# A change to a kernel

A Trainium2 kernel in Tile for eight cores. Each change is traced through the code before it is run; then its result is given, and at the end why.

## The inputs

From the reference program:

~~~python
kernel_name = 'mk_macaron_d1_jaxref_r8_ecfd3b'
~~~

The reference program's inputs, by name, type and shape, before any split over the cores:

~~~text
L0_attn_x: bfloat16 [8, 256, 128]
L0_attn_Wq: bfloat16 [512, 128]
L0_attn_Wk: bfloat16 [512, 128]
L0_attn_Wv: bfloat16 [1024, 128]
L0_attn_Wg: bfloat16 [1024, 128]
L0_attn_Wo: bfloat16 [128, 1024]
L0_attn_gn_weight: bfloat16 [1024]
L0_attn_gn_bias: bfloat16 [1024]
L0_ffn_ln1_g: bfloat16 [128]
L0_ffn_ln1_b: bfloat16 [128]
L0_ffn_w_qkv: bfloat16 [128, 384]
L0_ffn_b_qkv: bfloat16 [384]
L0_ffn_w_o: bfloat16 [128, 128]
L0_ffn_b_o: bfloat16 [128]
L0_ffn_ln2_g: bfloat16 [128]
L0_ffn_ln2_b: bfloat16 [128]
L0_ffn_gate_w: bfloat16 [128, 8]
L0_ffn_gate_b: bfloat16 [8]
L0_ffn_W1: bfloat16 [8, 128, 512]
L0_ffn_b1: bfloat16 [8, 512]
L0_ffn_W2: bfloat16 [8, 512, 128]
L0_ffn_b2: bfloat16 [8, 128]
~~~

## The kernel

This version passes the check below.

~~~python
import numpy as np
import ml_dtypes
import concourse.bass as bass
import concourse.tile as tile
from concourse import mybir
F32 = mybir.dt.float32
BF = mybir.dt.bfloat16
I32 = mybir.dt.int32
AF = mybir.ActivationFunctionType
ALU = mybir.AluOpType
AX = mybir.AxisListType
EPS = 1e-5
LIMIT = 60.0
SC = 8.0 ** -0.5
CF = 0.25
KB = 1.0 / (128.0 * CF)
MESH = ("core_a", "core_b", "hbm")
def input_shard_spec():
    return {"L0_attn_x": (MESH, None, None)}
def _tables():
    p = np.arange(128)
    t = np.arange(256, dtype=np.float64)
    inv = 1.0 / 10000.0 ** ((p % 32) * 2 / 64.0)
    ang = t[None, :] * inv[:, None]
    sgn = np.where(p % 64 < 32, -1.0, 1.0)[:, None]
    tab = np.zeros((128, 4, 2, 2, 256))
    for ot in range(4):
        h = ot * 2 + p // 64
        s = np.log2(1.0 - 2.0 ** (-5.0 - h))
        gq = 2.0 ** (t[None, :] * s[:, None]) / 8.0
        gk = 2.0 ** (-t[None, :] * s[:, None])
        tab[:, ot, 0, 0] = np.cos(ang) * gq
        tab[:, ot, 0, 1] = np.sin(ang) * gq * sgn
        tab[:, ot, 1, 0] = np.cos(ang) * gk
        tab[:, ot, 1, 1] = np.sin(ang) * gk * sgn
    return tab.reshape(128, -1).astype(np.float32).astype(ml_dtypes.bfloat16)
def kernel(tc, ins, outs):
    nc = tc.nc
    out = outs[0]
    I = {k.replace("L0_", ""): v for k, v in ins.items()}
    with tc.sbuf_pool(name="w", bufs=1) as W, tc.sbuf_pool(name="act", bufs=1) as P, \
            tc.sbuf_pool(name="rot", bufs=3) as R2, \
            tc.psum_pool(name="pa", bufs=2) as PA, tc.psum_pool(name="pb", bufs=4) as PB:
        cnt = [0]
        def pa(dt=F32):
            cnt[0] += 1
            return PA.tile([128, 1024], dt, tag="A", name=f"pa{cnt[0]}")
        def pb(dt=F32, n=512):
            cnt[0] += 1
            return PB.tile([128, n], dt, tag="B", name=f"pb{cnt[0]}")
        def sb(shape, dt, name):
            cnt[0] += 1
            return P.tile(shape, dt, name=f"{name}_{cnt[0]}")
        def wt(shape, dt, name):
            return W.tile(shape, dt, name=name)
        body(nc, tc, I, W, R2, pa, pb, sb, wt)
        x3 = body.x3
        every = W.tile([128, 8, 256], BF, name="every")
        with tc.collective(replica_groups=[list(range(8))], shared_outs=[every[:]], sems=1) as cc:
            (recv,) = cc.sems
            cc.remote_dma_broadcast_einops(every[:], x3[:], remote_sem=recv, repeat="R p f -> S p R f")
            cc.wait_inc(recv, 16, acquire=[every[:]])
        ov = out[:, :, :].rearrange("r (p a) d -> p r a d", a=2)
        nc.sync.dma_start(out=ov, in_=every[:].rearrange("p r (a d) -> p r a d", a=2))
def body(nc, tc, I, W, R2, pa, pb, sb, wt):
    V, S, G, T = nc.vector, nc.scalar, nc.gpsimd, nc.tensor
    with tc.manual_schedule():
        S.preload_act_table_set("natural_log_exp_and_others")
        tab_d = nc.inline_tensor(_tables(), name="tab_d")
        x0 = wt([128, 2, 128], BF, "x0")
        nc.sync.dma_start(out=x0[:], in_=I["attn_x"][0].rearrange("(p a) d -> p a d", a=2))
        vb = wt([128, 8], BF, "vb")
        vg = wt([8, 2, 128], BF, "vg")
        def vload(eng, c0, name, n=1):
            eng.dma_start(out=vb[:, c0:c0 + n], in_=I[name].rearrange("(c p) -> p c", p=128),
                          allow_slow_non_contiguous=True)
        vload(nc.sync, 0, "ffn_ln1_g")
        vload(nc.sync, 1, "ffn_ln1_b")
        wqkv = wt([128, 384], BF, "wqkv")
        nc.sync.dma_start(out=wqkv[:], in_=I["ffn_w_qkv"][:, :])
        vload(nc.sync, 2, "ffn_b_qkv", 3)
        w1 = wt([128, 8, 512], BF, "w1")
        w2 = wt([128, 8, 4, 128], BF, "w2")
        def wload(dst, name, e, pat, **kw):
            nc.sync.dma_start(out=dst[:, e], in_=I[name][e].rearrange(pat, **kw))
        vload(nc.sync, 5, "ffn_ln2_g")
        vload(nc.sync, 6, "ffn_ln2_b")
        wo_f = wt([128, 128], BF, "wo_f")
        nc.sync.dma_start(out=wo_f[:], in_=I["ffn_w_o"][:, :])
        woTf = wt([128, 128], BF, "woTf")
        nc.sync.dma_start_transpose(out=woTf[:], in_=I["ffn_w_o"][:, :])
        vload(nc.sync, 7, "ffn_b_o")
        b1b = wt([128, 8, 512], BF, "b1b")
        def b1load(e):
            nc.sync.dma_start(out=b1b[:, e, :].rearrange("p e f -> p (e f)"),
                              in_=I["ffn_b1"][e].rearrange("e f -> (e f)").rearrange("(o n) -> o n", o=1)
                              .to_broadcast([128, 2048]))
        wload(w1, "ffn_W1", slice(0, 4), "e d f -> d e f")
        b1load(slice(0, 4))
        gw_b = wt([128, 8], BF, "gw_b")
        nc.sync.dma_start(out=gw_b[:], in_=I["ffn_gate_w"][:, :])
        gb_bc = wt([128, 8], BF, "gb_bc")
        nc.sync.dma_start(out=gb_bc[:], in_=I["ffn_gate_b"].rearrange("(o d) -> o d", o=1).to_broadcast([128, 8]))
        b2r = wt([8, 128], BF, "b2r")
        nc.sync.dma_start(out=b2r[:], in_=I["ffn_b2"][:, :])
        wload(w1, "ffn_W1", slice(4, 8), "e d f -> d e f")
        b1load(slice(4, 8))
        wload(w2, "ffn_W2", slice(0, 4), "e (p j) d -> p e j d", j=4)
        wload(w2, "ffn_W2", slice(4, 8), "e (p j) d -> p e j d", j=4)
        nv = wt([128, 8, 128], BF, "nv")
        nc.sync.dma_start(out=nv[:], in_=I["attn_Wv"].rearrange("(a p) i -> p a i", p=128))
        wqT = wt([128, 2, 2, 512], BF, "wqT")
        nc.sync.dma_start_transpose(out=wqT[:, 0, 0, :], in_=I["attn_Wq"][:, :])
        nc.sync.dma_start_transpose(out=wqT[:, 1, 0, :], in_=I["attn_Wk"][:, :])
        wgT = wt([128, 1024], BF, "wgT")
        nc.sync.dma_start_transpose(out=wgT[:], in_=I["attn_Wg"][:, :])
        tab = wt([128, 4, 2, 2, 256], BF, "tab")
        nc.sync.dma_start(out=tab[:].rearrange("p a b c t -> p (a b c t)"), in_=tab_d[:, :])
        woT = wt([128, 8, 128], BF, "woT")
        nc.sync.dma_start_transpose(out=woT[:], in_=I["attn_Wo"][:, :])
        nc.sync.dma_start(out=vg[:, 0, :], in_=I["attn_gn_weight"].rearrange("(a b) -> a b", b=128))
        nc.sync.dma_start(out=vg[:, 1, :], in_=I["attn_gn_bias"].rearrange("(a b) -> a b", b=128))
        ones = wt([128, 128], BF, "ones")
        m16 = wt([128, 16], BF, "m16")
        ident = wt([128, 128], BF, "ident")
        epsc = wt([128, 2], F32, "epsc")
        warm = wt([128, 512], BF, "warm")
        M16 = wt([128, 16, 128], BF, "M16")
        cen = wt([128, 128], BF, "cen")
        identf = wt([128, 128], F32, "identf")
        cmask = wt([128, 128], BF, "cmask")
        sel = wt([128, 8, 128], BF, "sel")
        ebig = wt([128, 8, 128], BF, "ebig")
        v9s = [wt([128, 2, 16, 9], BF, f"v9_{i}") for i in range(2)]
        safes = [wt([128, 2, 128], BF, f"safe{i}") for i in range(2)]
        V.memset(ones[:], 1.0)
        G.affine_select(out=m16[:], in_=ones[:, 0:16], pattern=[[-8, 16]], compare_op=ALU.is_ge, fill=0.0, base=0,
                        channel_multiplier=1)
        G.affine_select(out=m16[:], in_=m16[:], pattern=[[8, 16]], compare_op=ALU.is_ge, fill=0.0, base=7,
                        channel_multiplier=-1)
        G.affine_select(out=ident[:], in_=ones[:], pattern=[[-1, 128]], compare_op=ALU.is_equal, fill=0.0, base=0,
                        channel_multiplier=1)
        V.memset(epsc[:, 0:1], EPS)
        V.memset(epsc[:, 1:2], EPS * EPS)
        V.memset(warm[:], 0.0)
        for i in range(2):
            h8 = slice(8 * i, 8 * i + 8)
            V.tensor_copy(M16[:, h8, :], m16[:, h8].unsqueeze(2).to_broadcast([128, 8, 128]))
        def heat(n):
            wp = pb()
            for _ in range(n):
                T.matmul(wp[:], lhsT=warm[:, 0:128], rhs=warm[:], start=True, stop=True)
        heat(7)
        vc = wt([128, 7], F32, "vc")
        def col(i):
            return vc[:, i:i + 1]
        def early_pool():
            G.memset(v9s[0][:], 1.0)
            G.tensor_copy(identf[:], ident[:])
            G.tensor_scalar_add(cen[:], ident[:], -1.0 / 128)
            G.tensor_copy(vc[:, 5:7], vb[:, 5:7])
            G.tensor_scalar_mul(bkb[:], vb[:, 6:7], KB)
            G.tensor_scalar(LC[:], cen[:], col(5), bkb[:], ALU.mult, ALU.add)
            for i, c in enumerate((4, 6, 7)):
                G.tensor_copy(cb_[:, i, :], vb[:, c:c + 1].to_broadcast([128, 128]))
            G.memset(safes[0][:], 0.0)
        def gate_pool():
            G.tensor_scalar_mul(gwg[:], gw_b[:], col(5))
        def late_pool():
            G.memset(safes[1][:], 0.0)
            G.memset(v9s[1][:], 1.0)
            G.memset(ebig[:], 0.0)
            G.memset(ebig[:].rearrange("p h c -> p (h c)")[:, 0:1024:129], 1.0 / 128)
            G.affine_select(out=sel[:], in_=ones[:].unsqueeze(1).to_broadcast([128, 8, 128]),
                            pattern=[[-1, 8], [0, 128]], compare_op=ALU.is_equal, fill=0.0, base=0,
                            channel_multiplier=1)
            G.affine_select(out=cmask[:], in_=ones[:], pattern=[[1, 128]], compare_op=ALU.is_ge, fill=0.0, base=0,
                            channel_multiplier=-1)
        w1a = wt([128, 8, 512], BF, "w1a")
        LC = wt([128, 128], BF, "LC")
        bkb = wt([128, 1], F32, "bkb")
        gwg = wt([128, 8], F32, "gwg")
        bobs = wt([128, 264], F32, "bobs")
        bobc, bob, gbb = bobs[:, 0:128], bobs[:, 128:256], bobs[:, 256:264]
        woc = wt([128, 128], BF, "woc")
        cb_ = wt([128, 3, 128], BF, "colb")
        def prep_w1(e, eng=None):
            ps = pb()
            T.matmul(ps[:], lhsT=LC[:], rhs=w1[:, e, :], start=True, stop=True)
            V.scalar_tensor_tensor(w1a[:, e, :], b1b[:, e, :], KB, ps[:], ALU.mult, ALU.add)
        def prep_woc():
            ps = pb()
            T.matmul(ps[:, 0:128], lhsT=woTf[:], rhs=cen[:], start=True, stop=True)
            S.copy(woc[:], ps[:, 0:128])
        def prep_small():
            ps = pb()
            T.matmul(ps[:, 0:128], lhsT=cb_[:, 0, :], rhs=woc[:], start=True, stop=False)
            T.matmul(ps[:, 0:128], lhsT=cb_[:, 2, :], rhs=cen[:], start=False, stop=True)
            T.matmul(ps[:, 128:256], lhsT=cb_[:, 0, :], rhs=wo_f[:], start=True, stop=False)
            T.matmul(ps[:, 128:256], lhsT=cb_[:, 2, :], rhs=ident[:], start=False, stop=True)
            T.matmul(ps[:, 256:264], lhsT=cb_[:, 1, :], rhs=gw_b[:], start=True, stop=False)
            T.matmul(ps[:, 256:264], lhsT=ident[:], rhs=gb_bc[:], start=False, stop=True)
            V.tensor_copy(bobs[:], ps[:, 0:264])
        wvT = wt([128, 8, 128], BF, "wvT")
        wow = wt([128, 8, 128], BF, "wow")
        wob = wt([128, 8, 128], BF, "wob")
        gnc = wt([128, 2, 8], F32, "gnc")
        def prep_rot():
            for w in range(2):
                o = wqT[:, w, 0, :].rearrange("p (b s i) -> p b s i", s=2, i=32)
                r = wqT[:, w, 1, :].rearrange("p (b s i) -> p b s i", s=2, i=32)
                for s in range(2):
                    G.tensor_copy(r[:, :, s, :], o[:, :, 1 - s, :])
        def prep_wv(half):
            ps = pb()
            for h in range(4):
                T.matmul(ps[:, 128 * h:128 * h + 128], lhsT=nv[:, 4 * half + h, :], rhs=cen[:], start=True, stop=True)
            V.tensor_copy(wvT[:, 4 * half:4 * half + 4, :].rearrange("p a b -> p (a b)"), ps[:])
        def prep_wo():
            ps = pb(BF, 1024)
            for i in range(2):
                T.transpose(ps[:, 8 * i:8 * i + 8], vg[:, i, :], ident[0:8, 0:8])
            V.tensor_copy(gnc[:].rearrange("p a b -> p (a b)"), ps[:, 0:16])
            for dst, i in ((wow, 0), (wob, 1)):
                G.tensor_tensor(out=dst[:], in0=woT[:], in1=gnc[:, i, :].unsqueeze(2).to_broadcast([128, 8, 128]),
                                op=ALU.mult)
        def stats(xt, mv, a):
            st = sb([128, 6], F32, "st")
            V.bn_stats(out=st[:], in_=xt[:, a, :])
            V.bn_aggr(out=mv[:, a, :], in_=st[:])
        def rstd(dst, src, scale=1.0, bias=None):
            l = sb([128, src.shape[-1]], F32, "l")
            S.activation(l[:], src, AF.Ln, bias=epsc[:, 0:1] if bias is None else bias, scale=scale)
            S.activation(dst, l[:], AF.Exp, scale=-0.5)
        def ffn(xin, n, fills, last):
            fills = dict(fills)
            def fill(k):
                for f in fills.get(k, ()):
                    f()
            q_ = lambda a: slice(128 * a, 128 * a + 128)
            mv = sb([128, 2, 2], F32, "mv")
            r2 = sb([128, 2], F32, "r2")
            r1 = sb([128, 2], F32, "r1")
            h = sb([128, 2, 128], BF, "h")
            hT = sb([128, 256], BF, "hT")
            hp = [pb(BF, 1024) for _ in range(2)]
            qs = sb([128, 256], BF, "qs")
            kT = sb([128, 256], BF, "kT")
            q16 = sb([128, 2, 16, 128], BF, "q16")
            xp = sb([128, 2, 128], F32, "xp")
            v9 = v9s[n]
            if n == 1:
                heat(7)
            for a in range(2):
                stats(xin, mv, a)
                rstd(r2[:, a:a + 1], mv[:, a, 1:2], 1.0 + EPS, epsc[:, 1:2])
            rstd(r1[:], mv[:, :, 1])
            for a in range(2):
                V.tensor_scalar(h[:, a, :], xin[:, a, :], mv[:, a, 0:1], r2[:, a:a + 1], ALU.subtract, ALU.mult)
                T.transpose(hp[a][:, 0:128], h[:, a, :], ident[:])
            if n == 0:
                V.tensor_copy(vc[:, 0:5], vb[:, 0:5])
            def mask_q(a, g, eng=V):
                eng.tensor_tensor(out=q16[:, a, 4 * g:4 * g + 4, :], in0=M16[:, 4 * g:4 * g + 4, :],
                                  in1=qs[:, q_(a)].unsqueeze(1).to_broadcast([128, 4, 128]), op=ALU.mult)
            V.tensor_scalar(hT[:, q_(0)], hp[0][:, 0:128], col(0), col(1), ALU.mult, ALU.add)
            S.activation(hT[:, q_(1)], hp[1][:, 0:128], AF.Identity, bias=col(1), scale=col(0))
            qp = [pb(), pb()]
            kp = pa()
            vp = pa()
            for a in range(2):
                T.matmul(qp[a][:, 0:128], lhsT=wqkv[:, 0:128], rhs=hT[:, q_(a)], start=True, stop=True)
                T.matmul(kp[:, 512 * a:512 * a + 128], lhsT=wqkv[:, 128:256], rhs=hT[:, q_(a)], start=True, stop=True)
            for a in range(2):
                T.matmul(vp[:, 512 * a:512 * a + 128], lhsT=hT[:, q_(a)], rhs=wqkv[:, 256:384], start=True, stop=True)
            for a in range(2):
                V.tensor_scalar(xp[:, a, :], xin[:, a, :], mv[:, a, 0:1], r1[:, a:a + 1], ALU.subtract, ALU.mult)
                if a == 0:
                    V.tensor_scalar_add(qs[:, 0:128], qp[0][:, 0:128], col(2))
                    mask_q(0, 0)
                    mask_q(0, 1)
            S.copy(kT[:, 0:128], kp[:, 0:128])
            S.copy(kT[:, 128:256], kp[:, 512:640])
            S.activation(qs[:, 128:256], qp[1][:, 0:128], AF.Identity, bias=col(2))
            for a in range(2):
                S.copy(v9[:, a, :, 0:8], vp[:, 512 * a:512 * a + 128].rearrange("p (h d) -> p h d", d=8))
            fill(6)
            for g in range(4):
                mask_q(1, g, G)
            PT = sb([128, 2, 2, 16, 128], BF, "PT")
            on = sb([128, 2, 128], BF, "on")
            safe = safes[n]
            fl = sb([128, 1], I32, "fl")
            xpc = sb([128, 2, 128], F32, "xpc")
            bx = sb([128, 2, 128], F32, "bx")
            sps = {}
            def sc(c):
                a, hg, kt = c // 4, (c // 2) % 2, c % 2
                sps[c] = sp = pa()
                for i in range(2):
                    g = 2 * hg + i
                    T.matmul(sp[:, 512 * i:512 * i + 512], lhsT=kT[:, q_(kt)],
                             rhs=q16[:, a, 4 * g:4 * g + 4, :].rearrange("p h q -> p (h q)"), start=True, stop=True)
            def ex(c):
                a, hg, kt = c // 4, (c // 2) % 2, c % 2
                S.activation(PT[:, kt, a, 8 * hg:8 * hg + 8, :].rearrange("p h q -> p (h q)"), sps[c][:], AF.Exp,
                             scale=SC)
            avs = {}
            def av(a, hg):
                if hg == 0:
                    avs[a] = pb()
                v = avs[a][:, 0:144].rearrange("p (h c) -> p h c", c=9)
                for i in range(8 * hg, 8 * hg + 8):
                    for kt in range(2):
                        T.matmul(v[:, i, :], lhsT=PT[:, kt, a, i, :], rhs=v9[:, kt, i, :], start=(kt == 0),
                                 stop=(kt == 1))
                hs = slice(8 * hg, 8 * hg + 8)
                rc = R2.tile([128, 8], F32, name="rcf")
                V.reciprocal(rc[:], v[:, hs, 8])
                V.tensor_tensor(out=on[:, a, 64 * hg:64 * hg + 64].rearrange("p (h c) -> p h c", c=8),
                                in0=v[:, hs, 0:8], in1=rc[:].unsqueeze(2).to_broadcast([128, 8, 8]), op=ALU.mult)
            def select(a, hs):
                V.copy_predicated(on[:, a, hs], fl[:, 0:1].to_broadcast([128, hs.stop - hs.start]), safe[:, a, hs])
            def bound():
                aq = sb([128, 2], F32, "aq")
                V.tensor_reduce(out=aq[:, 0:1], in_=qs[:], axis=AX.X, op=ALU.max, apply_absolute_value=True)
                V.tensor_reduce(out=aq[:, 1:2], in_=kT[:], axis=AX.X, op=ALU.max, apply_absolute_value=True)
                pr = sb([128, 128], BF, "pr")
                V.tensor_scalar(pr[:], ones[:], aq[:, 0:1], aq[:, 1:2], ALU.mult, ALU.mult)
                bp = pb()
                T.matmul(bp[:, 0:16], lhsT=pr[:], rhs=m16[:], start=True, stop=True)
                bm = sb([128, 1], F32, "bm")
                V.tensor_reduce(out=bm[:], in_=bp[:, 0:16], axis=AX.X, op=ALU.max)
                V.tensor_scalar(fl[:], bm[:], LIMIT / SC, None, ALU.is_gt)
            def fallback():
                rv = nc.values_load(fl[0:1, 0:1], min_val=0, max_val=1)
                with tc.If(rv != 0):
                    with tc.For_i(0, 16) as hd:
                        sp = pb()
                        tp = pb(BF, 1024)
                        for a in range(2):
                            T.matmul(sp[:, 0:256], lhsT=q16[:, a, bass.ds(hd, 1), :].rearrange("p h q -> p (h q)"),
                                     rhs=kT[:], start=True, stop=True)
                            nm = R2.tile([128, 1], F32, name="nm")
                            V.tensor_reduce(out=nm[:], in_=sp[:, 0:256], axis=AX.X, op=ALU.max, negate=True)
                            V.tensor_scalar_mul(nm[:], nm[:], SC)
                            pe = R2.tile([128, 256], BF, name="pe")
                            S.activation(pe[:], sp[:, 0:256], AF.Exp, bias=nm[:], scale=SC)
                            for kt in range(2):
                                T.transpose(tp[:, q_(kt)], pe[:, q_(kt)], ident[:])
                            pt = R2.tile([128, 256], BF, name="pts")
                            V.tensor_copy(pt[:], tp[:, 0:256])
                            avp = sp[:, 256:265]
                            for kt in range(2):
                                T.matmul(avp, lhsT=pt[:, q_(kt)],
                                         rhs=v9[:, kt, bass.ds(hd, 1), :].rearrange("p h c -> p (h c)"),
                                         start=(kt == 0), stop=(kt == 1))
                            rc = R2.tile([128, 1], F32, name="rc")
                            V.reciprocal(rc[:], sp[:, 264:265])
                            V.tensor_scalar_mul(safe[:, a, bass.ds(hd * 8, 8)], sp[:, 256:264], rc[:])
            oT = sb([128, 256], BF, "oT")
            yT, hf, hb = {}, {}, {}
            def o_T(a):
                op = pb(BF, 1024)
                T.transpose(op[:, 0:128], on[:, a, :], ident[:])
                V.tensor_copy(oT[:, q_(a)], op[:, 0:128])
            def y_0(a):
                yT[a] = pb()
                T.matmul(yT[a][:, 0:128], lhsT=xpc[:, a, :], rhs=identf[:], start=True, stop=False)
            def y_T(a):
                T.matmul(yT[a][:, 0:128], lhsT=woc[:], rhs=oT[:, q_(a)], start=False, stop=True)
            sy = {}
            def sq(a):
                sy[a] = sb([128, 128], BF, "sqy")
                S.activation(sy[a][:], yT[a][:, 0:128], AF.Square)
            def sumsq(a):
                T.matmul(yT[a][:, 128:256], lhsT=ones[:], rhs=sy[a][:], start=True, stop=True)
            rb = {}
            def rs(a):
                rb[a] = sb([128, 128], F32, "rb")
                rstd(rb[a][:], yT[a][:, 128:256], 1.0 / 128)
            def hh(a):
                hf[a] = sb([128, 128], F32, "hf")
                V.tensor_tensor(out=hf[a][:], in0=yT[a][:, 0:128], in1=rb[a][:], op=ALU.mult)
                hb[a] = sb([128, 128], BF, "hb")
                V.tensor_scalar_add(hb[a][:], hf[a][:], CF)
            lp, ew, acc = {}, {}, sb([128, 2, 128], F32, "acc")
            def gate_mm(a):
                lp[a] = pb()
                T.matmul(lp[a][:, 256:264], lhsT=hf[a][:], rhs=gwg[:], start=True, stop=True)
            gt, ge = {}, {}
            def gate1(a):
                gt[a] = sb([128, 16], F32, "lg")
                V.tensor_tensor(out=gt[a][:, 0:8], in0=lp[a][:, 256:264], in1=gbb, op=ALU.add)
                V.max(out=gt[a][:, 8:16], in_=gt[a][:, 0:8])
                sh = sb([128, 10], F32, "sh")
                G.tensor_scalar(sh[:], gt[a][:, 0:10], gt[a][:, 8:9], None, ALU.subtract)
                ge[a] = sb([128, 10], F32, "eg")
                S.activation(ge[a][:], sh[:], AF.Exp)
            def gate2(a):
                em = sb([128, 8], F32, "em")
                mk = sb([128, 8], F32, "mk")
                G.tensor_scalar(mk[:], gt[a][:, 0:8], gt[a][:, 9:10], None, ALU.is_ge)
                G.tensor_tensor(out=em[:], in0=mk[:], in1=ge[a][:, 0:8], op=ALU.mult)
                den = sb([128, 1], F32, "den")
                V.tensor_scalar(den[:], ge[a][:, 9:10], 2.0, 2.0, ALU.mult, ALU.add)
                rd = sb([128, 1], F32, "rd")
                V.reciprocal(rd[:], den[:])
                ew[a] = sb([128, 8], F32, "ew")
                V.tensor_scalar_mul(ew[a][:], em[:], rd[:])
            ewT = {}
            def base1(a):
                T.transpose(lp[a][0:8, 128:256], ew[a][:], identf[:])
                ewT[a] = sb([8, 128], BF, "ewT")
                V.tensor_scalar_mul(ewT[a][:], lp[a][0:8, 128:256], 2.0)
            def base2(a):
                T.matmul(lp[a][:, 0:128], lhsT=oT[:, q_(a)], rhs=wo_f[:], start=True, stop=False)
                T.matmul(lp[a][:, 0:128], lhsT=ewT[a][:], rhs=b2r[:], start=False, stop=True)
                V.scalar_tensor_tensor(acc[:, a, :], lp[a][:, 0:128], 0.5, bx[:, a, :], ALU.mult, ALU.add)
            up, hid, dn = {}, {}, {}
            def up_(a, u):
                up[a, u] = p = pa()
                for i in range(2):
                    for j in range(4):
                        T.matmul(p[:, 512 * i + 128 * j:512 * i + 128 * j + 128],
                                 lhsT=w1a[:, 2 * u + i, :].rearrange("p (c j) -> p j c", j=4)[:, j, :], rhs=hb[a][:],
                                 start=True, stop=True)
                hid[a, u] = R2.tile([128, 2, 512], BF, name="hid")
            def act(a, u, split=False):
                hflat = hid[a, u][:].rearrange("p e f -> p (e f)")
                if split:
                    S.activation(hid[a, u][:, 0, :], up[a, u][:, 0:512], AF.Relu)
                    V.tensor_scalar_max(hid[a, u][:, 1, :], up[a, u][:, 512:1024], 0.0)
                else:
                    S.activation(hflat, up[a, u][:], AF.Relu)
            def dn_(a, u):
                dn[a, u] = p = pb()
                for i in range(2):
                    for j in range(4):
                        T.matmul(p[:, q_(i)], lhsT=hid[a, u][:, i, 128 * j:128 * j + 128], rhs=w2[:, 2 * u + i, j, :],
                                 start=(j == 0), stop=(j == 3))
            res = acc if not last else wt([128, 256], BF, "mine")
            def comb(a, u):
                for i in range(2):
                    e = 2 * u + i
                    dst = acc[:, a, :]
                    if last and e == 7:
                        dst = res[:, q_(a)]
                    V.scalar_tensor_tensor(dst, dn[a, u][:, q_(i)], ew[a][:, e:e + 1], acc[:, a, :], ALU.mult, ALU.add)
            sc(0)
            ex(0)
            mask_q(0, 2)
            mask_q(0, 3)
            sc(1)
            ex(1)
            fill(0)
            sc(2)
            ex(2)
            bound()
            sc(3)
            ex(3)
            av(0, 0)
            sc(4)
            ex(4)
            fill(1)
            for a in range(2):
                G.tensor_tensor(out=xpc[:, a, :], in0=xp[:, a, :], in1=bobc, op=ALU.add)
            fallback()
            sc(5)
            av(0, 1)
            select(0, slice(0, 128))
            ex(5)
            sc(6)
            ex(6)
            y_0(0)
            o_T(0)
            fill(2)
            sc(7)
            y_T(0)
            sq(0)
            ex(7)
            sumsq(0)
            rs(0)
            G.tensor_tensor(out=bx[:], in0=xp[:], in1=bob.unsqueeze(1).to_broadcast([128, 2, 128]), op=ALU.add)
            G.tensor_scalar_mul(bx[:], bx[:], 0.5)
            G.tensor_tensor(out=bx[:], in0=bx[:], in1=xin[:], op=ALU.add)
            av(1, 0)
            select(1, slice(0, 64))
            fill(3)
            hh(0)
            up_(0, 0)
            av(1, 1)
            select(1, slice(64, 128))
            act(0, 0)
            y_0(1)
            up_(0, 1)
            o_T(1)
            gate_mm(0)
            y_T(1)
            gate1(0)
            dn_(0, 0)
            act(0, 1)
            sq(1)
            sumsq(1)
            gate2(0)
            fill(5)
            rs(1)
            up_(0, 2)
            base1(0)
            act(0, 2)
            hh(1)
            dn_(0, 1)
            base2(0)
            up_(0, 3)
            comb(0, 0)
            gate_mm(1)
            act(0, 3)
            gate1(1)
            comb(0, 1)
            dn_(0, 2)
            up_(1, 0)
            gate2(1)
            act(1, 0)
            comb(0, 2)
            dn_(0, 3)
            base1(1)
            up_(1, 1)
            act(1, 1, True)
            comb(0, 3)
            base2(1)
            dn_(1, 0)
            fill(4)
            up_(1, 2)
            act(1, 2, True)
            comb(1, 0)
            dn_(1, 1)
            up_(1, 3)
            act(1, 3, True)
            comb(1, 1)
            dn_(1, 2)
            dn_(1, 3)
            comb(1, 2)
            comb(1, 3)
            return res
        rt = {}
        def ret_ln(x1, a):
            if not rt:
                rt["h"] = sb([128, 2, 128], BF, "rh")
                rt["hT"] = sb([128, 256], BF, "rhT")
                rt["mv"] = sb([128, 2, 2], F32, "rmv")
                rt["rr"] = sb([128, 2], F32, "rrr")
            h, hT, mv, rr = rt["h"], rt["hT"], rt["mv"], rt["rr"]
            hp = pb(BF, 1024)
            stats(x1, mv, a)
            rstd(rr[:, a:a + 1], mv[:, a, 1:2])
            V.tensor_scalar(h[:, a, :], x1[:, a, :], mv[:, a, 0:1], rr[:, a:a + 1], ALU.subtract, ALU.mult)
            T.transpose(hp[:, 0:128], h[:, a, :], ident[:])
            V.tensor_copy(hT[:, a:256:2], hp[:, 0:128])
        def retention(x1, pre):
            heat(8)
            for a in range(2):
                ret_ln(x1, a)
            hT = rt["hT"]
            qk = sb([128, 4, 2, 256], BF, "qk")
            vt = sb([128, 2, 8, 128], BF, "vt")
            sg = sb([128, 8, 256], BF, "sg")
            ST = sb([128, 8, 3, 128], BF, "ST")
            sqo = sb([128, 8, 256], BF, "sqo")
            og = sb([128, 8, 256], BF, "og")
            u = sb([128, 8, 256], BF, "u")
            tmps, rps, sps = {}, {}, {}
            def rotm(ot, w):
                rps[ot, w] = ps = pb()
                for c in range(2):
                    T.matmul(ps[:, 256 * c:256 * c + 256], lhsT=wqT[:, w, c, 128 * ot:128 * ot + 128], rhs=hT[:],
                             start=True, stop=True)
            def rotv(ot, w):
                if w == 0:
                    tmps[ot] = R2.tile([128, 2, 2, 256], BF, name="rtmp")
                V.tensor_tensor(out=tmps[ot][:, w], in0=rps[ot, w][:].rearrange("p (c t) -> p c t", c=2),
                                in1=tab[:, ot, w], op=ALU.mult)
            def rota(ot, eng=G):
                eng.tensor_tensor(out=qk[:, ot], in0=tmps[ot][:, :, 0, :], in1=tmps[ot][:, :, 1, :], op=ALU.add)
            def gate(i):
                ps = pb()
                for k in range(2):
                    T.matmul(ps[:, 256 * k:256 * k + 256], lhsT=wgT[:, 256 * i + 128 * k:256 * i + 128 * k + 128],
                             rhs=hT[:], start=True, stop=True)
                S.activation(sg[:, 2 * i:2 * i + 2, :].rearrange("p a t -> p (a t)"), ps[:], AF.Silu)
            def val(c, a):
                ps = pb()
                T.matmul(ps[:], lhsT=hT[:, 128 * a:128 * a + 128],
                         rhs=wvT[:, 4 * c:4 * c + 4, :].rearrange("p a b -> p (a b)"), start=True, stop=True)
                S.copy(vt[:, a, 4 * c:4 * c + 4, :].rearrange("p a b -> p (a b)"), ps[:])
            def score(ot):
                ps = pa()
                for i in range(2):
                    rs_ = slice(64 * i, 64 * i + 64)
                    T.matmul(ps[:, 512 * i:512 * i + 256], lhsT=qk[rs_, ot, 1, 0:128], rhs=qk[rs_, ot, 0, :],
                             start=True, stop=True)
                for i in range(2):
                    rs_ = slice(64 * i, 64 * i + 64)
                    T.matmul(ps[:, 512 * i + 256:512 * i + 384], lhsT=qk[rs_, ot, 1, 128:256],
                             rhs=qk[rs_, ot, 0, 128:256], start=True, stop=True)
                sps[ot] = ps[:].rearrange("p (h b t) -> p h b t", h=2, b=4)
            def mask(ot):
                p4 = sps[ot]
                V.tensor_tensor(out=ST[:, 2 * ot:2 * ot + 2, 0:3:2, :], in0=p4[:, :, 0:3:2, :],
                                in1=cmask[:].unsqueeze(1).unsqueeze(1).to_broadcast([128, 2, 2, 128]), op=ALU.mult)
                S.copy(ST[:, 2 * ot:2 * ot + 2, 1, :], p4[:, :, 1, :])
            ops = {}
            def outp(ot):
                ps = pb()
                for i in range(2):
                    hd = 2 * ot + i
                    T.matmul(ps[:, 256 * i:256 * i + 256], lhsT=vt[:, 0, hd, :],
                             rhs=ST[:, hd, 0:2, :].rearrange("p a t -> p (a t)"), start=True, stop=True)
                    T.matmul(ps[:, 256 * i + 128:256 * i + 256], lhsT=vt[:, 1, hd, :], rhs=ST[:, hd, 2, :],
                             start=False, stop=True, skip_group_check=True)
                ops[ot] = ps
            def square(ot):
                ps = ops[ot]
                S.activation(sqo[:, 2 * ot:2 * ot + 2, :].rearrange("p a t -> p (a t)"), ps[:], AF.Square)
                V.tensor_tensor(out=og[:, 2 * ot:2 * ot + 2, :].rearrange("p a t -> p (a t)"), in0=ps[:],
                                in1=sg[:, 2 * ot:2 * ot + 2, :].rearrange("p a t -> p (a t)"), op=ALU.mult)
            pvs, r8s, prs = {}, {}, {}
            def var(half, first, last):
                if first:
                    pvs[half] = pb()
                for hd in range(4 * half + (0 if first else 2), 4 * half + (4 if last else 2)):
                    T.matmul(pvs[half][:, 0:256], lhsT=ebig[:, hd, :], rhs=sqo[:, hd, :], start=(hd == 4 * half),
                             stop=(hd == 4 * half + 3))
            def rnorm(half):
                lv = sb([128, 256], F32, "lv")
                S.activation(lv[:], pvs[half][:, 0:256], AF.Ln, bias=epsc[:, 0:1])
                r8s[half] = r8 = sb([128, 256], BF, "r8")
                S.activation(r8[:], lv[:], AF.Exp, scale=-0.5)
            def bcast(half):
                prs[half] = pr = pa()
                for k in range(4):
                    T.matmul(pr[:, 256 * k:256 * k + 256], lhsT=sel[:, 4 * half + k, :], rhs=r8s[half][:], start=True,
                             stop=True)
            def unorm(half):
                pr = prs[half]
                for k in range(2):
                    hs = slice(4 * half + 2 * k, 4 * half + 2 * k + 2)
                    V.tensor_tensor(out=u[:, hs, :].rearrange("p a t -> p (a t)"),
                                    in0=og[:, hs, :].rearrange("p a t -> p (a t)"),
                                    in1=pr[:, 512 * k:512 * k + 512], op=ALU.mult)
            yp = [None, None]
            def proj(a, srcs, wts, heads, last=False):
                if yp[a] is None:
                    yp[a] = pb()
                    fst = True
                else:
                    fst = False
                for hd in heads:
                    T.matmul(yp[a][:, 0:128], lhsT=srcs[:, hd, a:256:2], rhs=wts[:, hd, :], start=fst,
                             stop=last and hd == heads[-1])
                    fst = False
            S.preload_act_table_set("silu_and_others")
            rotm(0, 0)
            rotm(0, 1)
            gate(0)
            rotv(0, 0)
            rotv(0, 1)
            rota(0)
            rotm(1, 0)
            gate(1)
            rotm(1, 1)
            gate(2)
            rotv(1, 0)
            rotv(1, 1)
            rota(1)
            gate(3)
            rotm(2, 0)
            val(0, 0)
            val(0, 1)
            rotm(2, 1)
            rotv(2, 0)
            score(0)
            mask(0)
            S.preload_act_table_set("natural_log_exp_and_others")
            rotv(2, 1)
            rota(2)
            rotm(3, 0)
            rotm(3, 1)
            score(1)
            mask(1)
            outp(0)
            rotv(3, 0)
            rotv(3, 1)
            rota(3)
            square(0)
            val(1, 0)
            val(1, 1)
            outp(1)
            score(2)
            mask(2)
            square(1)
            outp(2)
            var(0, True, True)
            rnorm(0)
            score(3)
            mask(3)
            square(2)
            proj(0, sg, wob, range(8))
            bcast(0)
            unorm(0)
            outp(3)
            square(3)
            proj(1, sg, wob, range(8))
            var(1, True, True)
            rnorm(1)
            for a in range(2):
                proj(a, u, wow, range(0, 4))
            bcast(1)
            unorm(1)
            x2 = sb([128, 2, 128], F32, "x2")
            for a in range(2):
                proj(a, u, wow, range(4, 8), True)
                V.tensor_add(x2[:, a, :], yp[a][:, 0:128], x1[:, a, :])
            return x2
        early_pool()
        W1_ = lambda *es: [(lambda e=e: prep_w1(e)) for e in es]
        f1 = {
            6: [prep_woc, gate_pool],
            0: W1_(0),
            1: [prep_small] + W1_(1, 2),
            2: W1_(3),
            3: W1_(4, 5),
            5: W1_(6, 7) + [late_pool, prep_rot],
            4: [lambda: prep_wv(0), lambda: prep_wv(1), prep_wo],
        }
        x1 = ffn(x0, 0, f1, False)
        x2 = retention(x1, lambda: None)
        body.x3 = ffn(x2, 1, {}, True)
~~~

## The check

Each version is built for the chip and then run in the instruction-level simulator with its race detector on. The run must end, and the outputs must be finite and agree with the reference within bounds. A version can fail by a data race, a semaphore race, a deadlock, NaN or inf, wrong values, a read of memory that it has not written, or a refusal by the build. The simulator fills memory that was never written with NaN and refuses most reads of bytes that still belong to an earlier tile. Tile gives a tile its slot at its first write; tiles of one tag take their slots in the order in which the code first writes them, while other ready work may be reordered; a deadlock over slots is found when the kernel is built. The race detector takes semaphore waits and drains, with what follows from them, as order. Queue order serves between TensorE's matmuls and transposes, except in the row-tile case below; on another engine it does not order a compute instruction's write after an earlier compute instruction's read, whatever the distance. It also counts as data races, when nothing orders them, two engines on one PSUM bank and 32-partition quadrant, reads included; two matmuls from different row tiles of one tiling mode into one bank and quadrant; and two Pool instructions in which different Q7 cores both read or both write the same 16 partitions, the cores being counted from each operand's start partition. A wait on an engine's compute instruction covers its earlier compute instructions. Most reads of SBUF or PSUM bytes last written under another tensor's name are refused, padding included.

## Change 1, to the kernel above

~~~diff
--- before.py
+++ after.py
@@ -85,25 +85,25 @@
             nc.sync.dma_start(out=dst[:, e], in_=I[name][e].rearrange(pat, **kw))
         vload(nc.sync, 5, "ffn_ln2_g")
         vload(nc.sync, 6, "ffn_ln2_b")
-        wo_f = wt([128, 128], BF, "wo_f")
-        nc.sync.dma_start(out=wo_f[:], in_=I["ffn_w_o"][:, :])
-        woTf = wt([128, 128], BF, "woTf")
-        nc.sync.dma_start_transpose(out=woTf[:], in_=I["ffn_w_o"][:, :])
-        vload(nc.sync, 7, "ffn_b_o")
         b1b = wt([128, 8, 512], BF, "b1b")
         def b1load(e):
             nc.sync.dma_start(out=b1b[:, e, :].rearrange("p e f -> p (e f)"),
                               in_=I["ffn_b1"][e].rearrange("e f -> (e f)").rearrange("(o n) -> o n", o=1)
                               .to_broadcast([128, 2048]))
         wload(w1, "ffn_W1", slice(0, 4), "e d f -> d e f")
+        woTf = wt([128, 128], BF, "woTf")
+        nc.sync.dma_start_transpose(out=woTf[:], in_=I["ffn_w_o"][:, :])
+        wo_f = wt([128, 128], BF, "wo_f")
+        nc.sync.dma_start(out=wo_f[:], in_=I["ffn_w_o"][:, :])
+        vload(nc.sync, 7, "ffn_b_o")
         b1load(slice(0, 4))
         gw_b = wt([128, 8], BF, "gw_b")
         nc.sync.dma_start(out=gw_b[:], in_=I["ffn_gate_w"][:, :])
         gb_bc = wt([128, 8], BF, "gb_bc")
         nc.sync.dma_start(out=gb_bc[:], in_=I["ffn_gate_b"].rearrange("(o d) -> o d", o=1).to_broadcast([128, 8]))
+        wload(w1, "ffn_W1", slice(4, 8), "e d f -> d e f")
         b2r = wt([8, 128], BF, "b2r")
         nc.sync.dma_start(out=b2r[:], in_=I["ffn_b2"][:, :])
-        wload(w1, "ffn_W1", slice(4, 8), "e d f -> d e f")
         b1load(slice(4, 8))
         wload(w2, "ffn_W2", slice(0, 4), "e (p j) d -> p e j d", j=4)
         wload(w2, "ffn_W2", slice(4, 8), "e (p j) d -> p e j d", j=4)
@@ -215,7 +215,7 @@
             ps = pb()
             for h in range(4):
                 T.matmul(ps[:, 128 * h:128 * h + 128], lhsT=nv[:, 4 * half + h, :], rhs=cen[:], start=True, stop=True)
-            V.tensor_copy(wvT[:, 4 * half:4 * half + 4, :].rearrange("p a b -> p (a b)"), ps[:])
+            S.copy(wvT[:, 4 * half:4 * half + 4, :].rearrange("p a b -> p (a b)"), ps[:])
         def prep_wo():
             ps = pb(BF, 1024)
             for i in range(2):
@@ -314,6 +314,8 @@
                     for kt in range(2):
                         T.matmul(v[:, i, :], lhsT=PT[:, kt, a, i, :], rhs=v9[:, kt, i, :], start=(kt == 0),
                                  stop=(kt == 1))
+            def avn(a, hg):
+                v = avs[a][:, 0:144].rearrange("p (h c) -> p h c", c=9)
                 hs = slice(8 * hg, 8 * hg + 8)
                 rc = R2.tile([128, 8], F32, name="rcf")
                 V.reciprocal(rc[:], v[:, hs, 8])
@@ -321,14 +323,16 @@
                                 in0=v[:, hs, 0:8], in1=rc[:].unsqueeze(2).to_broadcast([128, 8, 8]), op=ALU.mult)
             def select(a, hs):
                 V.copy_predicated(on[:, a, hs], fl[:, 0:1].to_broadcast([128, hs.stop - hs.start]), safe[:, a, hs])
-            def bound():
+            bd = {}
+            def bound1():
                 aq = sb([128, 2], F32, "aq")
                 V.tensor_reduce(out=aq[:, 0:1], in_=qs[:], axis=AX.X, op=ALU.max, apply_absolute_value=True)
                 V.tensor_reduce(out=aq[:, 1:2], in_=kT[:], axis=AX.X, op=ALU.max, apply_absolute_value=True)
-                pr = sb([128, 128], BF, "pr")
-                V.tensor_scalar(pr[:], ones[:], aq[:, 0:1], aq[:, 1:2], ALU.mult, ALU.mult)
+                bd["pr"] = sb([128, 128], BF, "pr")
+                V.tensor_scalar(bd["pr"][:], ones[:], aq[:, 0:1], aq[:, 1:2], ALU.mult, ALU.mult)
+            def bound2():
                 bp = pb()
-                T.matmul(bp[:, 0:16], lhsT=pr[:], rhs=m16[:], start=True, stop=True)
+                T.matmul(bp[:, 0:16], lhsT=bd["pr"][:], rhs=m16[:], start=True, stop=True)
                 bm = sb([128, 1], F32, "bm")
                 V.tensor_reduce(out=bm[:], in_=bp[:, 0:16], axis=AX.X, op=ALU.max)
                 V.tensor_scalar(fl[:], bm[:], LIMIT / SC, None, ALU.is_gt)
@@ -385,6 +389,7 @@
                 hb[a] = sb([128, 128], BF, "hb")
                 V.tensor_scalar_add(hb[a][:], hf[a][:], CF)
             lp, ew, acc = {}, {}, sb([128, 2, 128], F32, "acc")
+            body.acc = acc
             def gate_mm(a):
                 lp[a] = pb()
                 T.matmul(lp[a][:, 256:264], lhsT=hf[a][:], rhs=gwg[:], start=True, stop=True)
@@ -393,10 +398,10 @@
                 gt[a] = sb([128, 16], F32, "lg")
                 V.tensor_tensor(out=gt[a][:, 0:8], in0=lp[a][:, 256:264], in1=gbb, op=ALU.add)
                 V.max(out=gt[a][:, 8:16], in_=gt[a][:, 0:8])
-                sh = sb([128, 10], F32, "sh")
-                G.tensor_scalar(sh[:], gt[a][:, 0:10], gt[a][:, 8:9], None, ALU.subtract)
                 ge[a] = sb([128, 10], F32, "eg")
-                S.activation(ge[a][:], sh[:], AF.Exp)
+                V.tensor_scalar(ge[a][:], gt[a][:, 0:10], gt[a][:, 8:9], None, ALU.subtract)
+            def gexp(a):
+                S.activation(ge[a][:], ge[a][:], AF.Exp)
             def gate2(a):
                 em = sb([128, 8], F32, "em")
                 mk = sb([128, 8], F32, "mk")
@@ -453,13 +458,15 @@
             mask_q(0, 3)
             sc(1)
             ex(1)
-            fill(0)
+            bound1()
             sc(2)
             ex(2)
-            bound()
+            bound2()
             sc(3)
             ex(3)
+            fill(0)
             av(0, 0)
+            avn(0, 0)
             sc(4)
             ex(4)
             fill(1)
@@ -468,67 +475,75 @@
             fallback()
             sc(5)
             av(0, 1)
+            avn(0, 1)
             select(0, slice(0, 128))
             ex(5)
             sc(6)
             ex(6)
+            fill(2)
             y_0(0)
             o_T(0)
-            fill(2)
+            fill(8)
             sc(7)
             y_T(0)
             sq(0)
             ex(7)
-            sumsq(0)
-            rs(0)
             G.tensor_tensor(out=bx[:], in0=xp[:], in1=bob.unsqueeze(1).to_broadcast([128, 2, 128]), op=ALU.add)
             G.tensor_scalar_mul(bx[:], bx[:], 0.5)
             G.tensor_tensor(out=bx[:], in0=bx[:], in1=xin[:], op=ALU.add)
+            heat(4)
+            sumsq(0)
+            rs(0)
             av(1, 0)
+            avn(1, 0)
             select(1, slice(0, 64))
+            heat(2)
+            av(1, 1)
+            hh(0)
+            avn(1, 1)
+            select(1, slice(64, 128))
+            y_0(1)
+            up_(0, 0)
+            act(0, 0)
             fill(3)
-            hh(0)
-            up_(0, 0)
-            av(1, 1)
-            select(1, slice(64, 128))
-            act(0, 0)
-            y_0(1)
-            up_(0, 1)
             o_T(1)
             gate_mm(0)
+            up_(0, 1)
             y_T(1)
+            sq(1)
             gate1(0)
+            gexp(0)
+            act(0, 1)
             dn_(0, 0)
-            act(0, 1)
-            sq(1)
+            gate2(0)
             sumsq(1)
-            gate2(0)
             fill(5)
             rs(1)
             up_(0, 2)
+            act(0, 2)
             base1(0)
-            act(0, 2)
-            hh(1)
             dn_(0, 1)
             base2(0)
+            comb(0, 0)
+            hh(1)
             up_(0, 3)
-            comb(0, 0)
             gate_mm(1)
+            comb(0, 1)
+            dn_(0, 2)
             act(0, 3)
             gate1(1)
-            comb(0, 1)
-            dn_(0, 2)
+            gexp(1)
             up_(1, 0)
+            act(1, 0)
             gate2(1)
-            act(1, 0)
             comb(0, 2)
             dn_(0, 3)
             base1(1)
             up_(1, 1)
-            act(1, 1, True)
+            act(1, 1)
             comb(0, 3)
+            dn_(1, 0)
             base2(1)
-            dn_(1, 0)
             fill(4)
             up_(1, 2)
             act(1, 2, True)
@@ -538,28 +553,30 @@
             act(1, 3, True)
             comb(1, 1)
             dn_(1, 2)
+            fill(7)
             dn_(1, 3)
             comb(1, 2)
             comb(1, 3)
             return res
         rt = {}
-        def ret_ln(x1, a):
+        def ret_ln1(x1, a):
             if not rt:
                 rt["h"] = sb([128, 2, 128], BF, "rh")
                 rt["hT"] = sb([128, 256], BF, "rhT")
                 rt["mv"] = sb([128, 2, 2], F32, "rmv")
                 rt["rr"] = sb([128, 2], F32, "rrr")
+            stats(x1, rt["mv"], a)
+            rstd(rt["rr"][:, a:a + 1], rt["mv"][:, a, 1:2])
+        def ret_ln2(x1, a):
             h, hT, mv, rr = rt["h"], rt["hT"], rt["mv"], rt["rr"]
             hp = pb(BF, 1024)
-            stats(x1, mv, a)
-            rstd(rr[:, a:a + 1], mv[:, a, 1:2])
             V.tensor_scalar(h[:, a, :], x1[:, a, :], mv[:, a, 0:1], rr[:, a:a + 1], ALU.subtract, ALU.mult)
             T.transpose(hp[:, 0:128], h[:, a, :], ident[:])
             V.tensor_copy(hT[:, a:256:2], hp[:, 0:128])
-        def retention(x1, pre):
-            heat(8)
-            for a in range(2):
-                ret_ln(x1, a)
+        def retention(x1):
+            heat(6)
+            ret_ln1(x1, 1)
+            ret_ln2(x1, 1)
             hT = rt["hT"]
             qk = sb([128, 4, 2, 256], BF, "qk")
             vt = sb([128, 2, 8, 128], BF, "vt")
@@ -666,28 +683,28 @@
             rotv(0, 1)
             rota(0)
             rotm(1, 0)
+            rotm(1, 1)
             gate(1)
-            rotm(1, 1)
             gate(2)
             rotv(1, 0)
             rotv(1, 1)
             rota(1)
+            rotm(2, 0)
+            rotm(2, 1)
+            score(0)
             gate(3)
-            rotm(2, 0)
             val(0, 0)
-            val(0, 1)
-            rotm(2, 1)
             rotv(2, 0)
-            score(0)
             mask(0)
-            S.preload_act_table_set("natural_log_exp_and_others")
             rotv(2, 1)
             rota(2)
-            rotm(3, 0)
-            rotm(3, 1)
+            val(0, 1)
+            S.preload_act_table_set("natural_log_exp_and_others")
             score(1)
             mask(1)
             outp(0)
+            rotm(3, 0)
+            rotm(3, 1)
             rotv(3, 0)
             rotv(3, 1)
             rota(3)
@@ -724,14 +741,16 @@
         early_pool()
         W1_ = lambda *es: [(lambda e=e: prep_w1(e)) for e in es]
         f1 = {
-            6: [prep_woc, gate_pool],
-            0: W1_(0),
-            1: [prep_small] + W1_(1, 2),
-            2: W1_(3),
-            3: W1_(4, 5),
-            5: W1_(6, 7) + [late_pool, prep_rot],
-            4: [lambda: prep_wv(0), lambda: prep_wv(1), prep_wo],
+            6: [prep_woc],
+            0: W1_(0, 1),
+            1: W1_(2) + [prep_small] + W1_(3),
+            2: W1_(4),
+            8: W1_(5),
+            3: W1_(6),
+            5: W1_(7) + [gate_pool, late_pool, prep_rot],
+            4: [lambda: ret_ln1(body.acc, 0), prep_wo],
+            7: [lambda: ret_ln2(body.acc, 0), lambda: prep_wv(0), lambda: prep_wv(1)],
         }
         x1 = ffn(x0, 0, f1, False)
-        x2 = retention(x1, lambda: None)
+        x2 = retention(x1)
         body.x3 = ffn(x2, 1, {}, True)
~~~

### Trace

1. The hunks, in order.
   - DMA loads: `woTf`, `wo_f` and the `ffn_b_o` column move behind the first half of `w1`. The second half of `w1` moves ahead of `b2r`.
   - `prep_wv`: evacuation of the tag "B" tile moves from V to S, into `wvT`.
   - `av` is split into `av` (matmuls) and `avn` (reciprocal and multiply, tag "rcf").
   - `bound` is split into `bound1` and `bound2`, with `pr` passed through `bd`.
   - `body.acc = acc` is added.
   - `gate1` writes the difference into `ge[a]` on V; `gexp` applies Exp in place; `sh` is gone.
   - The main sequence of `ffn` is reordered: `heat(4)` and `heat(2)` are added, `fill(8)` and `fill(7)` are new, and `act(1, 1)` is unsplit.
   - `ret_ln` is split into `ret_ln1` and `ret_ln2`; token half 0 runs from the fills of the first `ffn`.
   - `retention`: `rotm`, `gate`, `val`, `score` and the table preload are reordered.
   - Table `f1`: preparations move among keys 6, 0, 1, 2, 8, 3, 5, 4, 7. `gate_pool` moves from key 6 to key 5.

2. DMA loads. Does any reader come ahead of its load? All the moved lines still stand in the load list, before `early_pool()` and every fill. `prep_woc` reads `woTf` at `fill(6)`, and `prep_small` reads `wo_f` at `fill(1)`. Tile derives the waits from these accesses. Both transposes and copies stay on `nc.sync`, so no second transposing stream appears. Closed.

3. `prep_wv` on S. `S.copy(wvT[...], ps[:])` reads PSUM and writes SBUF in BF. The Trainium skill's PSUM page lets ScalarE read PSUM. `wvT` is read first by `val(0, 0)` in `retention`, after `fill(7)`. Closed.

4. `av`/`avn`. `avs[a]` is made when `hg == 0`; each `avn` follows its `av`. In `av(1, 1)` the matmuls write the bank that `avn(1, 0)` reads on V; both accesses name one tile, so Tile orders them. Each kt pair closes its group before the next `start`, so clearing bits loses no open sum. Closed.

5. `bound1`/`bound2`. `qs` and `kT` are complete before `bound1()`. `bd["pr"]` is written there and read in `bound2`, two lines later. `fl` is written before `fallback()`. Closed.

6. `gexp`. V writes `ge[a]` whole (10 columns) and S reads and rewrites it. `gate2` reads it after `gexp(a)` for both a. The pointer scalar is F32 in SBUF. Closed.

7. Tag "B", four slots, in the new order. Could five tiles be held at once?
   - `avs[0]` spans `fill(1)`, where each `ps` is transient, and `fallback()`, which adds `sp` and `tp`: 3.
   - `yT[0]`, `avs[1]` and a heat tile: 3. `hh(0)` and `avn(1, 1)` free the first two.
   - `yT[1]`, `lp[0]`, `dn[0,0]`, plus the `ps` of `prep_w1(7)` at `fill(5)`: 4.
   - At `dn_(0, 1)`: `yT[1]`, `lp[0]`, `dn[0,0]`, `dn[0,1]`: 4. Then `base2(0)`, `comb(0, 0)` and `hh(1)` free three.
   - At the end: `lp[1]` with `dn[0,3]`, then `dn[1,0]`; at `fill(7)`, `dn[1,2]` with one transient: 2.
   - Retention: `ops[0]` with two `rps` for ot 3: 3.
   Closed at the limit of 4.

8. Tag "A", two slots. Each `sc(c)` is emptied by `ex(c)` no later than the next `sc`. `up_(0, 3)` is emptied by `act(0, 3)` before `up_(1, 0)`. In retention, `score(0)` is read by `mask(0)` before `score(1)`. "hid" has three slots: at `act(0, 2)` only u=1 and u=2 are held. Closed.

9. `w1a` against `up_`. Unit u needs e = 2u and 2u+1.
   - e 0, 1 at `fill(0)`; e 2, 3 at `fill(1)`; e 4 at `fill(2)`; e 5 at `fill(8)`; e 6 at `fill(3)`; e 7 at `fill(5)`.
   - `up_(0, 2)` follows `fill(5)`, and so does `up_(0, 3)`.
   All written first. Closed.

10. `gate_pool` under key 5. Its one line is `G.tensor_scalar_mul(gwg[:], gw_b[:], col(5))`, the only write of `gwg` in the code. Where is the first read? `gate_mm` has `rhs=gwg[:]`. The new order in the first `ffn` call is `fill(3)`, `o_T(1)`, `gate_mm(0)`, `up_(0, 1)`, `y_T(1)`, `sq(1)`, `gate1(0)`, `gexp(0)`, `act(0, 1)`, `dn_(0, 0)`, `gate2(0)`, `sumsq(1)`, `fill(5)`.
    So `gate_mm(0)` is traced before `gate_pool`. With `n == 0` no earlier call has filled `gwg`. The tile is `wt([128, 8], F32, "gwg")`, in a pool with bufs=1 under its own name, so no other tile's write supplies those bytes.
    Could tracked dependencies reverse the two? Tile follows code order: a read followed by a write is a write-after-read, and the write waits for the read. The matmul for `lp[0][:, 256:264]` therefore takes 8 columns that nothing has written. Before the change, key 6 ran `gate_pool` ahead of `sc(0)`. This is a read before the only write, on every schedule.

11. `ret_ln1(body.acc, 0)` at `fill(4)`. Half 0 of `acc` gets its last write in `comb(0, 3)`, earlier in the code. `rt` is made there, and `ret_ln2` reads it at `fill(7)`. Half 1 is done at the start of `retention`, after `comb(1, 3)`. Closed.

12. Retention tables. `gate(3)` (Silu) precedes the preload of `natural_log_exp_and_others`, and only S copies fall between. The `rstd` of half 1 precedes the preload of `silu_and_others`. `score(0)` reads `qk[:, 0]` after `rota(0)`. Closed.

13. The new heats write only a private tile from `warm`, and `late_pool` and `prep_rot` keep their key. `ebig`, `sel` and `cmask` are read only in retention. Closed.

14. Weighing. The single fault is step 10: `gwg` is read by `gate_mm(0)` before its only write in `fill(5)`. It is certain, independent of timing, and met in the first `ffn`. The forecast is a read of never-written memory. The simulator's NaN fill could make it show as NaN downstream in `gate1(0)`, but the read itself comes first.

Verdict before the run: it reads memory that it has not written, or goes out of bounds (chance of passing: 3 in 100).

### Result

The version read memory that it had not written, or went out of bounds.

~~~text
concourse.bass_interp.WorkerFailure: Worker process crashed during simulation: 1 (exit code 1), 2 (exit code 1), 3 (exit code 1), 4 (exit code 1), 5 (exit code 1), 6 (exit code 1), 7 (exit code 1), 8 (exit code 1)
Worker 1 raised RuntimeError: Attempt to read data for sbuf tensor gwg_192 (id: 42) accessed memory that's uninitialized
(The other workers' errors are in this exception's `raised`, and on stderr.)
~~~

## Trying a fix

Step 10 already found this. The uninitialized `gwg_192` (id: 42) that Worker 1 names is the tile `gwg`, taken by `gate_mm(0)` before `gate_pool` in `fill(5)`. The repair keeps `gate_pool` out of key 6 and gives it to key 3, the last fill ahead of `gate_mm(0)`.

~~~diff
--- before.py
+++ after.py
@@ -747,6 +747,6 @@
             2: W1_(4),
             8: W1_(5),
-            3: W1_(6),
-            5: W1_(7) + [gate_pool, late_pool, prep_rot],
+            3: W1_(6) + [gate_pool],
+            5: W1_(7) + [late_pool, prep_rot],
             4: [lambda: ret_ln1(body.acc, 0), prep_wo],
             7: [lambda: ret_ln2(body.acc, 0), lambda: prep_wv(0), lambda: prep_wv(1)],
~~~

`fill(3)` stands before `o_T(1)` and `gate_mm(0)`, so `gwg` is written before its first read, and `gw_b` and `vc[:, 5:7]` are ready by then. The move adds no tile and no PSUM use. The remaining risk is a second fault that the stop hid. Chance of passing: 90 in 100.

The patched version passed the check.

The pass confirms that the order now holds: `fill(3)` writes `gwg` ahead of `gate_mm(0)`; the patched version was not run on a chip. The patch cures the fault. It gives up only the later place of `gate_pool` under key 5: in code order the multiply now precedes the two Pool operations of `gate2(0)`, where under key 5 it followed them. Keys 2 and 8 stand ahead of the read too. The run bounds no slot count exactly.

## Why change 1 failed

Tile takes its dependencies from code order: a write that follows a read waits for that read, so no schedule could reverse the two. Before the change, `gate_pool` under key 6 stood ahead of `sc(0)`, and that alone protected the matmul. On a chip (not run), the matmul would take whatever those SBUF bytes held, and the gate of the first token half would be computed from it. That follows from the code.

The trace in hindsight. The forecast was right, and step 10 decided it. Step 5 miscounts at "two lines later": `sc(2)` and `ex(2)` stand between `bound1()` and `bound2()`, so the read is three lines later; its conclusion is not touched. The patched version keeps the other orders of change 1, and its build met no deadlock over slots, which agrees with steps 7 and 8 without proving each count.

To carry over. When preparation work is moved between fill points, find for each moved helper the first read of every tile it writes, and confirm that the new fill point is traced before that read in the first call.
